# A change to a kernel

A Trainium2 kernel in raw Bass. Each change is traced through the code before it is run; then its result is given, and at the end why.

## The inputs

From the reference program:

~~~python
kernel_name = 'mk_decoder_postln_d4_seqx_r8_7c8a6e'
~~~

The reference program's inputs, by name, type and shape:

~~~text
x: float32 [32, 128, 128]
ctx_512: float32 [32, 77, 64]
L0_attn_Wq: float32 [128, 128]
L0_attn_Wk: float32 [128, 128]
L0_attn_Wv: float32 [128, 128]
L0_attn_Wo: float32 [128, 128]
L0_xattn_Wq: float32 [128, 128]
L0_xattn_bq: float32 [128]
L0_xattn_Wk: float32 [64, 128]
L0_xattn_bk: float32 [128]
L0_xattn_Wv: float32 [64, 128]
L0_xattn_bv: float32 [128]
L0_ffn_Wfc_s: float32 [128, 512]
L0_ffn_bfc_s: float32 [512]
L0_ffn_Wproj_s: float32 [512, 128]
L0_ffn_bproj_s: float32 [128]
L0_ffn_Wr: float32 [128, 8]
L0_ffn_Wfc: float32 [8, 128, 512]
L0_ffn_bfc: float32 [8, 512]
L0_ffn_Wproj: float32 [8, 512, 128]
L0_ffn_bproj: float32 [8, 128]
L1_attn_Wq: float32 [4, 128, 128]
L1_attn_Wk: float32 [4, 128, 128]
L1_attn_Wv: float32 [4, 128, 128]
L1_attn_Wo: float32 [4, 128, 128]
L1_attn_bo: float32 [4, 128]
L1_attn_ln1_g: float32 [4, 128]
L1_attn_ln1_b: float32 [4, 128]
L1_attn_W1: float32 [4, 128, 512]
L1_attn_b1: float32 [4, 512]
L1_attn_W2: float32 [4, 512, 128]
L1_attn_b2: float32 [4, 128]
L1_attn_ln2_g: float32 [4, 128]
L1_attn_ln2_b: float32 [4, 128]
L1_xattn_Wq: float32 [128, 128]
L1_xattn_Wkv: float32 [256, 64]
L1_xattn_Wo: float32 [128, 128]
L1_ffn_gate_w: float32 [8, 128]
L1_ffn_gate_b: float32 [8]
L1_ffn_w0: float32 [8, 256, 128]
L1_ffn_b0: float32 [8, 256]
L1_ffn_w1: float32 [8, 256, 128]
L1_ffn_b1: float32 [8, 256]
L1_ffn_w2: float32 [8, 128, 256]
L1_ffn_b2: float32 [8, 128]
L2_attn_Wq: float32 [128, 128]
L2_attn_bq: float32 [128]
L2_attn_Wk: float32 [128, 128]
L2_attn_bk: float32 [128]
L2_attn_Wv: float32 [128, 128]
L2_attn_bv: float32 [128]
L2_attn_Wo: float32 [128, 128]
L2_attn_bo: float32 [128]
L2_xattn_ln1_g: float32 [128]
L2_xattn_ln1_b: float32 [128]
L2_xattn_ln2_g: float32 [128]
L2_xattn_ln2_b: float32 [128]
L2_xattn_a1_wq: float32 [16, 128, 32]
L2_xattn_a1_wk: float32 [16, 128, 32]
L2_xattn_a1_wv: float32 [16, 128, 32]
L2_xattn_a1_li1_w: float32 [512, 128]
L2_xattn_a1_li1_b: float32 [128]
L2_xattn_a1_lnx_g: float32 [128]
L2_xattn_a1_lnx_b: float32 [128]
L2_xattn_a1_lny_g: float32 [128]
L2_xattn_a1_lny_b: float32 [128]
L2_xattn_a1_ln3_g: float32 [128]
L2_xattn_a1_ln3_b: float32 [128]
L2_xattn_a1_li2_w: float32 [128, 512]
L2_xattn_a1_li2_b: float32 [512]
L2_xattn_a1_li3_w: float32 [512, 128]
L2_xattn_a1_li3_b: float32 [128]
L2_xattn_a2_wq: float32 [16, 128, 32]
L2_xattn_a2_wk: float32 [16, 64, 32]
L2_xattn_a2_wv: float32 [16, 64, 32]
L2_xattn_a2_li1_w: float32 [512, 128]
L2_xattn_a2_li1_b: float32 [128]
L2_xattn_a2_lnx_g: float32 [128]
L2_xattn_a2_lnx_b: float32 [128]
L2_xattn_a2_lny_g: float32 [64]
L2_xattn_a2_lny_b: float32 [64]
L2_xattn_a2_ln3_g: float32 [128]
L2_xattn_a2_ln3_b: float32 [128]
L2_xattn_a2_li2_w: float32 [128, 512]
L2_xattn_a2_li2_b: float32 [512]
L2_xattn_a2_li3_w: float32 [512, 128]
L2_xattn_a2_li3_b: float32 [128]
L2_ffn_weight: float32 [128, 128]
L3_attn_W_q: float32 [128, 128]
L3_attn_b_q: float32 [128]
L3_attn_W_k: float32 [128, 128]
L3_attn_b_k: float32 [128]
L3_attn_W_v: float32 [128, 128]
L3_attn_b_v: float32 [128]
L3_attn_W_o: float32 [128, 128]
L3_attn_b_o: float32 [128]
L3_attn_rel_k_table: float32 [5, 8]
L3_attn_rel_v_table: float32 [5, 8]
L3_xattn_Wq: float32 [128, 128]
L3_xattn_bq: float32 [128]
L3_xattn_Wk: float32 [64, 128]
L3_xattn_bk: float32 [128]
L3_xattn_Wv: float32 [64, 128]
L3_xattn_bv: float32 [128]
L3_ffn_Wq: float32 [128, 128]
L3_ffn_Wk: float32 [128, 128]
L3_ffn_Wv: float32 [128, 128]
L3_ffn_Wo: float32 [128, 128]
L3_ffn_bo: float32 [128]
L3_ffn_Wr: float32 [128, 8]
L3_ffn_We1: float32 [8, 128, 512]
L3_ffn_be1: float32 [8, 512]
L3_ffn_We2: float32 [8, 512, 128]
L3_ffn_be2: float32 [8, 128]
L3_ffn_ln1_g: float32 [128]
L3_ffn_ln1_b: float32 [128]
L3_ffn_ln2_g: float32 [128]
L3_ffn_ln2_b: float32 [128]
~~~

## The kernel

This version passes the check below. Parts that the changes do not touch are left out, as marked.

~~~python
from contextlib import ExitStack
import concourse.bass as bass
from concourse import mybir
F32 = mybir.dt.float32
BF16 = mybir.dt.bfloat16
I32 = mybir.dt.int32
U32 = mybir.dt.uint32
ALU = mybir.AluOpType
ACT = mybir.ActivationFunctionType
AX_X = mybir.AxisListType.X
P = 128
BATCH = 32
CTX_LEN, CTX_DIM = 77, 64
CHAINS = 2
PER = 4
GROUP = CHAINS * PER
GROUPS = BATCH // GROUP
TOK = PER * P
CTOK = PER * CTX_LEN
# ... lines 20 to 24 left out
DEPTH = 4
SLOTS = 4
TOKENS = BATCH * P
ROW_BLOCK = 256
TILES = ROW_BLOCK // P
MOST = TOKENS // ROW_BLOCK
BLOCKS = 2 * TOKENS // ROW_BLOCK + EXPERTS - 1
ROWS = EXPERTS * TOKENS + TOKENS
# ... lines 33 to 38 stand in the diff
        out.append(("L0_attn_" + n, 128))
    for lv in ("L0", "L3"):
        out += [(lv + "_xattn_Wq", 128), (lv + "_xattn_Wk", 128), (lv + "_xattn_Wv", 128),
                (lv + "_xattn_bq", 1), (lv + "_xattn_bk", 1), (lv + "_xattn_bv", 1)]
    out += [("L0_ffn_Wr", EXPERTS), ("L0_ffn_b1", 4), ("L0_ffn_b2", 1)]
    for i in range(DEPTH):
        out += [(f"L1_{i}_{n}", 1) for n in ("bo", "ln1_g", "ln1_b", "ln2_g", "ln2_b", "b2")]
        out.append((f"L1_{i}_b1", 4))
# ... lines 47 to 52 left out
    for a in ("L2_a1_", "L2_a2_"):
        out += [(a + n, 1) for n in ("lnx_g", "lnx_b", "lny_g", "lny_b", "ln3_g", "ln3_b", "li1_b", "li3_b")]
        out.append((a + "li2_b", 4))
    out.append(("L2_ffn_W", 128))
# ... lines 57 to 66 left out
def expert_entries(glu):
    if glu:
        return [("w1", 256), ("w0", 256), ("w2", 256), ("b1", 2), ("b0", 2), ("b2", 128)]
    return [("W1", 512), ("W2", 512), ("b1", 4), ("b2", 128)]
def shared_pieces():
    out = {"L0_ffn_shared": [("L0_ffn_W1_s", 512), ("L0_ffn_W2_s", 512)]}
# ... lines 73 to 79 stand in the diff
        out[a + "_mlp"] = [(f"{a}_li{k}", 512) for k in (2, 3)]
    return out
def streamed():
    out, at = [], {}
    column = 0
    for name, entries in shared_pieces().items():
        at[name] = column
        column += columns(entries)[1]
# ... lines 88 to 98 stand in the diff
    for g in range(GROUPS):
        for i in range(DEPTH):
            piece(f"L1_{i}", g, [("proj", (tagged(f"L1_{i}", g), c)) for c in range(CHAINS)])
            piece(f"L1_{i}_mlp", g, [("proj", (tagged(f"L1_{i}_mlp", g), c)) for c in range(CHAINS)])
    blocks_of("L1_ffn", True)
    for g in range(GROUPS):
        for a in ("L2_a1", "L2_a2"):
            piece(a + "_qk", g, [("k_raw", (tagged(a, g), c, PER - 1)) for c in range(CHAINS)])
            piece(a + "_vo", g, [("proj", (tagged(a, g), c)) for c in range(CHAINS)])
            piece(a + "_mlp", g, [("proj", (tagged(a + "_mlp", g), c)) for c in range(CHAINS)])
    blocks_of("L3_ffn", False)
    return out
def columns(entries):
    at, out = 0, {}
    for name, n in entries:
        out[name] = (at, n)
        at += n
    return out, at
def tagged(name, g):
    return f"{name}#{g}"
# ... lines 119 to 121 left out
def sequence(part, g):
    seq = []
    X, ctx = f"x{g}", f"ctx{g}"
    def norm(name, src, after, dst, **k):
        seq.append(dict(kind="norm", name=name, src=src, after=after, dst=dst, eps=1e-5, g=None, add=None, behind=None,
                        centred=False) | k)
        return ("normed", name)
    def mha(name, src, after, res, dst, **k):
        seq.append(dict(kind="mha", name=name, src=src, after=after, res=res, dst=dst, D=8, nk=P, mask=None,
                        rope=False, rel=False, kv=None, kv_after=None, bias=False, bo=None, post=False,
                        linear=False, wipes=False, wiped=None) | k)
        return ("residual", name)
    def xattn(name, after):
        seq.append(dict(kind="xattn", name=name, src=X, after=after))
        return ("residual", name)
    def mlp(name, src, after, res, dst, adds, **k):
        seq.append(dict(kind="mlp", name=name, src=src, after=after, res=res, dst=dst, adds=adds) | k)
        return ("residual", name)
    def route(name, base, src, after, **k):
        seq.append(dict(kind="route", name=name, base=base, src=src, after=after, glu=False) | k)
    def combine(name, src):
        seq.append(dict(kind="combine", name=name, src=src))
        return ("residual", name)
    if part == 0:
        e = mha("L0_attn", X, ("x_loaded", ""), X, "u", mask="causal", rope=True)
        e = norm("L0_attn_ln", "u", e, X)
        e = xattn("L0_xattn", e)
        e = norm("L0_xattn_ln", "u", e, X, centred=True)
        route("L0_route", "L0_ffn", X, e, on="logits")
    elif part == 1:
        e = combine("L0_combine", X)
        e = norm("L0_ffn_ln", "u", e, X)
# ... lines 154 to 166 stand in the diff
    elif part == 2:
        e = combine("L1_combine", X)
        e = norm("L1_ffn_ln", "u", e, X)
        e = mha("L2_attn", X, e, X, "u", mask="causal", bias=True, bo="L2_attn_bo")
        e = norm("L2_attn_ln", "u", e, X, centred=True)
        e = norm("L2_ln1", X, e, "y", g="L2_ln1", centred=True)
        e = norm("L2_a1_lnx", "y", e, "hn", g="L2_a1_lnx", g2="L2_a1_lny", dst2="hn2")
        e = mha("L2_a1", "hn", e, "y", "z", D=32, kv="hn2", kv_after=e, post=True, bo="L2_a1_li1_b")
        e = norm("L2_a1_ln3", "z", e, "hn", g="L2_a1_ln3")
        e = mlp("L2_a1_mlp", "hn", e, "z", "y", ["y"], W1="L2_a1_li2", b1="L2_a1_li2_b", W2="L2_a1_li3",
                b2="L2_a1_li3_b")
        e = norm("L2_ln2", "y", e, "y", g="L2_ln2")
        e = norm("L2_a2_lnx", "y", e, "hn", g="L2_a2_lnx")
        c = norm("L2_a2_lny", ctx, ("ctx_loaded", "2"), "yc", g="L2_a2_lny", rows=CTX_DIM, cols=CTOK,
                 behind="L2_a2_lnx")
        e = mha("L2_a2", "hn", e, "y", "z", D=32, nk=CTX_LEN, kv="yc", kv_after=c, bo="L2_a2_li1_b", wipes=True)
        e = norm("L2_a2_ln3", "z", e, "hn", g="L2_a2_ln3")
        e = mlp("L2_a2_mlp", "hn", e, "z", "u", ["y", X], W1="L2_a2_li2", b1="L2_a2_li2_b", W2="L2_a2_li3",
                b2="L2_a2_li3_b")
        e = norm("L2_xattn_ln", "u", e, X)
        seq.append(dict(kind="linear", name="L2_ffn", src=X, after=e))
        e = norm("L2_ffn_ln", "u", ("residual", "L2_ffn"), X, centred=True)
        e = mha("L3_attn", X, e, X, "u", mask="far", rel=True, bias=True, bo="L3_attn_bo",
                wiped="L2_a2")
        e = norm("L3_attn_ln", "u", e, X, centred=True)
        e = xattn("L3_xattn", e)
        e = norm("L3_xattn_ln", "u", e, X, centred=True)
        e = mha("L3_ffn", X, e, X, "u", bo="L3_ffn_bo")
        e = norm("L3_ffn_ln1", "u", e, X, g="L3_ffn_ln1", eps=1e-6, centred=True)
        route("L3_route", "L3_ffn", X, e, on="probs")
    else:
        e = combine("L3_combine", X)
        e = norm("L3_ffn_ln2", "u", e, "u", g="L3_ffn_ln2", eps=1e-6, add="y")
        e = norm("L3_ffn_ln", "u", e, X)
    for st in seq:
        st["group"], st["part"] = g, part
        for k in ("name", "behind", "wiped", "W1", "W2"):
            if st.get(k):
                st[k] = tagged(st[k], g)
        for k in ("after", "kv_after"):
            if st.get(k):
                st[k] = (st[k][0], tagged(st[k][1], g))
    return seq
MIXTURES = [dict(kind="experts", name="L0_ffn", route="L0_route", combine="L0_combine", shared=True,
                 act=ACT.Gelu_apprx_tanh, glu=False),
            dict(kind="experts", name="L1_ffn", route="L1_route", combine="L1_combine", shared=False,
                 act=ACT.Silu, glu=True),
            dict(kind="experts", name="L3_ffn", route="L3_route", combine="L3_combine", shared=False,
                 act=ACT.Gelu, glu=False)]
def whole():
    out = []
    for part in range(len(MIXTURES) + 1):
        for g in range(GROUPS):
            out += sequence(part, g)
        if part < len(MIXTURES):
            out.append(MIXTURES[part])
    return out
SEQ = whole()
def segments(seq):
    out, combine, norms, prev = [], None, [], None
    for st in seq:
        if st["kind"] == "norm":
            norms.append(st)
# ... lines 230 to 236 left out
        out.append(dict(combine=combine, norms=norms, stage=st, prev=prev))
        st["hooks"], st["drained"] = (0, 0, 0, 0) if st.get("D") == 32 else (0, 0, 1), 0 if st.get("linear") else 3
# ... lines 239 to 241 left out
    out.append(dict(combine=combine, norms=norms, stage=None, prev=prev))
# ... lines 243 to 246 left out
    for _ in front:
# ... lines 248 to 252 left out
        for _ in range(2 * len(seg["norms"])):
# ... lines 254 to 256 left out
        for _ in range(2 * len(seg["norms"]) + (1 if seg["combine"] else 0) - 2):
# ... lines 258 to 264 left out
class Events:
# ... lines 266 to 274 left out
    def made(self, label, key, by=1):
        self.counts[label] = self.counts.get(label, 0) + by
        assert (label, key) not in self.seen, (label, key)
        self.seen[(label, key)] = self.counts[label]
        return self.sem(label), by
    def have(self, label, key):
        assert not self.known or (label, key) in self.known, (label, key)
        return self.sem(label), self.known.get((label, key), 1)
class Banks:
    def __init__(self, psum, rings):
        self.psum, self.rings, self.n, self.tenant, self.place = psum, rings, {}, {}, {}
    def take(self, ring, tile, freed_by):
        i = self.rings[ring][self.n.get(ring, 0) % len(self.rings[ring])]
        self.n[ring] = self.n.get(ring, 0) + 1
        before = self.tenant.get(i)
# ... lines 290 to 294 left out
def decoder(nc, io, known):
    small_at, small_cols = columns(small_entries())
    stream, big_at, block_at, slot_cols = streamed(), {}, {}, 0
    for i, p in enumerate(stream):
        p["slot"] = i % SLOTS
        slot_cols = max(slot_cols, p["width"])
        if p["block"]:
            block_at[p["block"]] = p["slot"]
        big_at |= {(name, p["group"]): (p["slot"], *where) for name, where in columns(p["entries"])[0].items()}
    slot_of = {p["name"]: p["slot"] for p in stream}
# ... lines 305 to 309 left out
    with ExitStack() as ctx:
        def sb(name, shape, dt=F32):
            return ctx.enter_context(nc.sbuf_tensor(name, shape, dt))
# ... lines 313 to 316 left out
        slots = [sb(f"slot{i}", [P, slot_cols]) for i in range(SLOTS)]
        def W(name, rows=P):
# ... lines 319 to 322 left out
            slot, o, n = big_at[name, g]
            return slots[slot][0:rows, o:o + n]
        def E(st, b, name):
            o, n = columns(expert_entries(st["glu"]))[0][name]
            return slots[block_at[st["name"], b]][:, o:o + n]
# ... lines 328 to 334 left out
        after_mask = sb("after_mask", [P, P])
        eps = {1e-5: sb("eps5", [P, 1]), 1e-6: sb("eps6", [P, 1])}
        tern = sb("tern", [P, P])
        tcol = sb("tcol", [P, 4])
        rel_col = sb("rel_col", [P, 6])
# ... lines 340 to 345 stand in the diff
        for n in ("u", "y", "hn", "hn2", "sq", "part", "q", "k", "oL1"):
            B[n] = [sb(f"{n}_{c}", [P, TOK]) for c in C]
        for g in range(GROUPS):
            B[f"x{g}"] = [sb(f"x{g}_{c}", [P, TOK]) for c in C]
            B[f"ctx{g}"] = B[f"ctx{g - 2}"] if g >= 2 else [sb(f"ctx{g}_{c}", [CTX_DIM, CTOK]) for c in C]
# ... lines 351 to 355 left out
        silu = [(B["hn"][c], B["hn2"][c]) for c in C]
# ... lines 357 to 382 left out
        lcol = [sb(f"lcol{c}", [P, 4 * PER * 4]) for c in C]
# ... lines 384 to 396 left out
        bcol = sb("bcol", [P, 5, EXPERTS])
        bsq = part[1][:, 0:EXPERTS * EXPERTS].rearrange("p (a b) -> p a b", a=EXPERTS)
        bsteps = part[0][:, 0:EXPERTS * MOST].rearrange("p (a b) -> p a b", a=EXPERTS)
        blist = part[1][:, EXPERTS * EXPERTS:EXPERTS * EXPERTS + 4 * BLOCKS].rearrange("p (i b) -> p i b", i=4)
        table = sb("table", [P, 2, BLOCKS], I32)
# ... lines 402 to 407 stand in the diff
        xturn = [qd[0][:, (4 + i) * ROW_BLOCK:(5 + i) * ROW_BLOCK] for i in range(2)]
        place = [qd[0][:, 6 * ROW_BLOCK + i * TILES:6 * ROW_BLOCK + (i + 1) * TILES] for i in range(3)]
        yrow = [qd[1][:, i * ROW_BLOCK:(i + 1) * ROW_BLOCK].rearrange("p (s d) -> p s d", s=TILES) for i in range(2)]
        px = [part[c][:, 0:CTOK].rearrange("p (s k) -> p s k", s=PER) for c in C]
# ... lines 412 to 420 left out
        with nc.Block() as block:
            @block.sync
            def _(sp):
                sp.dma_start(small[:], io["w_small"]).then_inc(w_small, 16)
            @block.gpsimd
            def _(pool):
# ... lines 427 to 436 left out
                for name, back in (("causal", 0), ("far", -2)):
                    keep(mask[name], ALU.is_ge, MASKED, back, -1, 1).then_inc(shaped, 1)
# ... lines 439 to 441 left out
                nc.gpsimd.memset(slots[SLOTS - 1][:], 0.0)
# ... lines 443 to 449 left out
            @block.vector
            def _(dve):
                step = [0]
                def link(ins):
                    step[0] += 1
                    ins.then_inc(setup_step, 1)
                    dve.wait_ge(setup_step, step[0])
# ... lines 457 to 466 left out
                link(nc.vector.tensor_reduce(tcol[:, 0:1], w, AX_X, ALU.add, apply_absolute_value=True))
                nc.vector.tensor_scalar(rel_col[:, 0:3], W("L3_rel_k"), W("L3_attn_bk"), None, ALU.add)
                nc.vector.tensor_scalar(rel_col[:, 3:6], W("L3_rel_v"), W("L3_rel_v")[:, 0:1], None, ALU.subtract)
# ... lines 470 to 497 left out
            def _(pe):
# ... lines 499 to 508 left out
        made, have = ev.made, ev.have
# ... lines 510 to 548 left out
        with nc.Block() as block:
            @block.tensor
            def _(pe):
# ... lines 552 to 554 left out
                def arrived(piece):
                    pe.wait_ge(*have(f"weights{slot_of[piece]}", piece))
# ... lines 557 to 575 left out
                def centre(st, c, ring, i):
# ... lines 577 to 582 left out
                    nc.tensor.matmul(b[0:rows, 0:w], (center if rows == P else center64)[:],
                                     B[st["src"]][c][0:rows, 0:w],
                                     start=True, stop=True).then_inc(*made("centred", (n, c)))
# ... lines 586 to 805 left out
                def xattn_head(st, c):
# ... lines 807 to 810 left out
                    pe.wait_ge(*input_of(("ctx_loaded", tagged(str(st["part"]), st["group"])), c))
# ... lines 812 to 882 left out
                        ins = nc.tensor.matmul(out, cols(B[st["src"]][c], s), W(st["base"] + "_Wr"), start=True,
                                               stop=True)
# ... lines 885 to 890 left out
                        ins = nc.tensor.transpose(cols(b, s), cols(B[st["src"]][c], s), ident[:])
# ... lines 892 to 1007 left out
                        nc.tensor.matmul(b[:, 0:TOK], tern[:], B[st["src"]][c][:], start=True,
                                         stop=True).then_inc(*made("proj", (st["name"], c)))
# ... lines 1010 to 1042 left out
            def _(act):
# ... lines 1044 to 1049 left out
                def square(st, c):
                    n, rows, w = st["name"], st.get("rows", P), st.get("cols", TOK)
                    act.wait_ge(*(input_of(st["after"], c) if st["centred"] else have("centred", (n, c))))
# ... lines 1053 to 1313 left out
            def _(dve):
                linked = [0]
                def link(ins):
                    linked[0] += 1
                    ins.then_inc(*made("vector_step", linked[0]))
                    dve.wait_ge(*have("vector_step", linked[0]))
                V = nc.vector
                def apply(st, c):
# ... lines 1322 to 1326 left out
                    if untagged(n)[0] == "L3_ffn_ln1":
                        dve.wait_ge(*have(f"kept{c}", (st["group"], c)))
# ... lines 1329 to 1339 left out
                    if st["add"]:
                        dve.wait_ge(*have(f"kept_back{c}", (st["group"], c)))
                        V.scalar_tensor_tensor(dst, dst, shift, B[st["add"]][c][:], ALU.add,
                                               ALU.add).then_inc(*made("normed", (n, c)))
                    else:
                        V.tensor_scalar(dst, dst, shift, None, ALU.add).then_inc(*made("normed", (n, c)))
                def mha_head(st, c):
# ... lines 1347 to 1375 left out
                    else:
                        for a in "qk":
# ... lines 1378 to 1387 left out
                            elif st["bias"]:
                                V.tensor_scalar(out, raw, W(f"{n}_b{a}"), None, ALU.add).then_inc(*made(a, (n, c)))
# ... lines 1390 to 1408 left out
                        V.tensor_scalar(B["hn"][c][:], raw, rel_col[:, 4:5], None, ALU.add)
# ... lines 1410 to 1428 left out
                def mha(st, second, then):
# ... lines 1430 to 1441 left out
                    def global_heads(c):
# ... lines 1443 to 1450 left out
                        V.tensor_tensor(lctx[c][:], lctx[c][:], W("lin_block", 64).unsqueeze(1)
                                        .to_broadcast([64, PER, 64]), ALU.mult).then_inc(*made("lin_ctx", (n, c)))
# ... lines 1453 to 1475 left out
                    def invert(t):
# ... lines 1477 to 1494 left out
                        if t == 0 and untagged(n)[0] == "L2_a1" and st["group"]:
                            for i in C:
                                dve.wait_ge(*have(f"scattered{i}", (tagged("L3_route", st["group"] - 1), i, 1, PER - 1)))
                        if D == 32:
                            ins = V.tensor_copy(out[:].rearrange("p j (r d) -> p j r d", r=4),
                                                inv[:].rearrange("p (r j) -> p j r", r=4).unsqueeze(3)
                                                .to_broadcast([P, 4, 4, 32]))
                        elif D == 16:
                            ins = V.tensor_copy(out[:, 0, 0:64].rearrange("p (r j d) -> p r j d", r=2, j=2),
                                                by_block[:, 0:2, 0:2].unsqueeze(3).to_broadcast([P, 2, 2, 16]))
                        else:
                            for i, a in enumerate([inv[:]] + [nearexp[t % 2][:, i, :] for i in range(per_feature(st) - 1)]):
                                ins = V.tensor_copy(out[:, i, :].rearrange("p (h d) -> p h d", h=HEADS),
                                                    a.unsqueeze(2).to_broadcast([P, HEADS, P // HEADS]))
                        ins.then_inc(*made("wide", (n, c, s)))
                    def untangle(t):
                        c, s = items[t]
                        for r in blocks(st):
# ... lines 1513 to 1519 left out
                            if st["post"]:
                                ins = V.tensor_tensor(out, raw, after_mask[:].unsqueeze(1).to_broadcast([P, J, P]), ALU.mult)
# ... lines 1522 to 1525 left out
                    def context(t):
# ... lines 1527 to 1531 left out
                        if st["rel"]:
                            v_own, v_before = cols(B["hn2"][c], s), cols(B["hn"][c], s)
# ... lines 1534 to 1549 left out
                    def add_residual(c):
                        b = banks.where(("proj", n, c))[:, 0:TOK]
                        dve.wait_ge(*have("proj", (n, c)))
                        if st["bo"]:
                            bo = out_bias[untagged(n)[0]][:] if untagged(n)[0] in out_bias else W(st["bo"])
                            V.scalar_tensor_tensor(B[st["dst"]][c][:], b, bo, B[st["res"]][c][:], ALU.add,
                                                   ALU.add).then_inc(*made("residual", (n, c)))
# ... lines 1557 to 1563 stand in the diff
                            step(second)
                        if t == st["drained"]:
                            drain(second)
                        if st["linear"] and t in (0, 4):
                            global_softmax(t // 4)
# ... lines 1569 to 1576 left out
                        if t != 1 and t != 3:
                            drain(late[0].get(t, iter(())))
# ... lines 1579 to 1586 left out
                def xattn_head(st, c):
                    n = st["name"]
                    for a, N in (("q", TOK), ("k", CTOK)):
                        dve.wait_ge(*have(a + "_raw", (n, c)))
                        V.tensor_scalar(B[a][c][:, 0:N], banks.where((a + "_raw", n, c))[:, 0:N], W(f"{n}_b{a}"), None,
                                        ALU.add).then_inc(*made(a, (n, c)))
                    yield
                def xattn(st, second, then):
                    n = st["name"]
                    for c in C:
# ... lines 1597 to 1599 left out
                        V.tensor_reduce(xcol[c][:, 0, :], banks.where(("xscores", n, c))[:, 0:CTOK]
                                        .rearrange("p (s k) -> p s k", s=PER), AX_X, ALU.max, negate=True
                                        ).then_inc(*made("xmax", (n, c)))
                    for c in C:
                        dve.wait_ge(*have("xexp", (n, c)))
                        link(V.tensor_reduce(xcol[c][:, 1, :], px[c], AX_X, ALU.add))
                        link(V.reciprocal(xcol[c][:, 2, :], xcol[c][:, 1, :]))
                        V.tensor_tensor(px[c], px[c], xcol[c][:, 2, :].unsqueeze(2).to_broadcast([P, PER, CTX_LEN]), ALU.mult
# ... lines 1608 to 1612 left out
                def mlp(st, second, then):
                    n = st["name"]
                    drain(second)
                    for c in C:
# ... lines 1617 to 1619 left out
                        if not st["adds"]:
                            V.scalar_tensor_tensor(dst, b, W(st["b2"]), B[st["res"]][c][:], ALU.add, ALU.add
                                                   ).then_inc(*made("residual", (n, c)))
                            continue
                        V.scalar_tensor_tensor(part[c][:], b, W(st["b2"]), B[st["res"]][c][:], ALU.add, ALU.add
# ... lines 1625 to 1635 left out
                def route_head(st, c):
# ... lines 1637 to 1641 left out
                    if st["on"] == "probs":
                        link(V.tensor_reduce(top, raw, AX_X, ALU.max))
                        V.tensor_tensor(first, raw, bc(top), ALU.subtract).then_inc(*made("logits_in", (n, c)))
# ... lines 1645 to 1655 left out
                def choose(st, c):
# ... lines 1657 to 1696 left out
                    V.tensor_tensor(k[6], k[0], k[2], ALU.subtract).then_inc(*made("gate_gap", (n, c)))
                    yield
                def number(st, c):
# ... lines 1700 to 1708 left out
                    begun(V.tensor_tensor(T[5], raw[:, 0:PER * EXPERTS].rearrange("p (s e) -> p s e", s=PER),
                                          carry[:, q].unsqueeze(1).to_broadcast(wide), ALU.add))
# ... lines 1711 to 1719 left out
                    begun(V.tensor_reduce(rank[:, q], gtmp[c][:, 6:8], AX_X, ALU.add))
# ... lines 1721 to 1726 left out
                def divide(st, c):
                    n, g = st["name"], st["group"]
# ... lines 1729 to 1744 left out
                def route(st, second, then):
                    if st["group"] == 0:
# ... lines 1747 to 1760 left out
                def list_blocks(st):
                    last = tagged(st["route"], GROUPS - 1)
                    count, nb, upto, shift = (bcol[:, i] for i in range(4))
                    square = [P, EXPERTS, EXPERTS]
# ... lines 1765 to 1770 stand in the diff
                                         W("steps").unsqueeze(1).to_broadcast(stepped), ALU.is_gt))
                    link(V.tensor_reduce(nb, bsteps, AX_X, ALU.add))
                    link(V.tensor_tensor(sq, nb.unsqueeze(1).to_broadcast(square),
                                         W("upto").rearrange("p (a b) -> p a b", a=EXPERTS), ALU.mult))
                    link(V.tensor_reduce(upto, sq, AX_X, ALU.add))
                    link(V.tensor_tensor(shift, upto, nb, ALU.subtract))
                    link(V.scalar_tensor_tensor(shift, shift, float(ROW_BLOCK), W("expert_base"), ALU.mult, ALU.subtract))
                    number = W("block_number")
                    link(V.tensor_tensor(btmp[:, 0], upto.unsqueeze(1).to_broadcast(many),
                                         number.unsqueeze(2).to_broadcast(many), ALU.is_le))
                    link(V.tensor_reduce(blist[:, 0], btmp[:, 0], AX_X, ALU.add))
                    link(V.tensor_scalar(blist[:, 0], blist[:, 0], float(EXPERTS - 1), None, ALU.min))
                    link(V.tensor_tensor(btmp[:, 1], blist[:, 0].unsqueeze(2).to_broadcast(many),
                                         W("expert_number").unsqueeze(1).to_broadcast(many), ALU.is_equal))
                    link(V.tensor_tensor(btmp[:, 1], btmp[:, 1], shift.unsqueeze(1).to_broadcast(many), ALU.mult))
                    link(V.tensor_reduce(blist[:, 1], btmp[:, 1], AX_X, ALU.add))
                    link(V.scalar_tensor_tensor(blist[:, 2], number, float(ROW_BLOCK), blist[:, 1], ALU.mult, ALU.subtract))
                    link(V.tensor_tensor(btmp[:, 1], blist[:, 0].unsqueeze(2).to_broadcast(many),
                                         W("expert_number").unsqueeze(1).to_broadcast(many), ALU.is_equal))
                    link(V.tensor_tensor(btmp[:, 1], btmp[:, 1], carry[:, ALL].unsqueeze(1).to_broadcast(many), ALU.mult))
                    link(V.tensor_reduce(blist[:, 3], btmp[:, 1], AX_X, ALU.add))
                    link(V.tensor_tensor(blist[:, 3], blist[:, 3], blist[:, 2], ALU.subtract))
                    tiles = [P, BLOCKS, TILES]
                    inside = W("in_block").unsqueeze(1).to_broadcast(tiles)
                    link(V.tensor_tensor(held[:, 0], blist[:, 3].unsqueeze(2).to_broadcast(tiles), inside, ALU.is_gt))
                    link(V.tensor_scalar(held[:, 1], held[:, 0], -1.0, 1.0, ALU.mult, ALU.add))
                    sink = btmp[:, 0].rearrange("p b e -> p (b e)")[:, 0:BLOCKS * TILES].rearrange("p (b s) -> p b s", b=BLOCKS)
                    link(V.scalar_tensor_tensor(sink, number.unsqueeze(2).to_broadcast(tiles), float(ROW_BLOCK), inside,
# ... lines 1799 to 1802 left out
                def experts(st, second, then):
                    n = st["name"]
                    drain(second)
                    if st["shared"]:
                        for i in range(ALL + 1):
# ... lines 1808 to 1818 left out
                            if i:
                                g, c = groups_chains[i - 1]
                                dve.wait_ge(*have("shared_raw", (n, g, c)))
                                V.scalar_tensor_tensor(B[f"x{g}"][c][:], banks.where(("shared_raw", n, g, c))[:, 0:TOK],
                                                       W("L0_ffn_b2"), B[f"x{g}"][c][:], ALU.add, ALU.add
                                                       ).then_inc(*made("shared", (n, g, c)))
# ... lines 1825 to 1913 left out
            def _(pool):
                linked, summed = [0], []
                def link(ins):
                    linked[0] += 1
                    ins.then_inc(*made("pool_step", linked[0]))
                    pool.wait_ge(*have("pool_step", linked[0]))
                def mha(st):
                    n = st["name"]
                    if summed_by_pool(st, 0):
                        for t, (c, s) in enumerate(items):
# ... lines 1924 to 1931 left out
                            width = 64 if nk == P else 32
# ... lines 1933 to 1949 left out
                def scatter(st):
                    n = st["name"]
                    for c in C:
                        q = st["group"] * CHAINS + c
                        pool.wait_ge(*have("row", (n, c)))
                        for i in range(2):
# ... lines 1956 to 1963 left out
                            if i == 0:
                                pool.wait_ge(*have("to_row", (n, c)))
                                if st["group"] == 0 and st["base"] == "L0_ffn" and c == 0:
                                    pool.wait_ge(*have("rows_zeroed", ZEROING - 1))
                            for s in S:
                                nc.gpsimd.indirect_dma_start(
                                    io["expert_rows"], bass.IndirectOffsetOnAxis(ap=to_row[c][:, i, s:s + 1], axis=0),
                                    numbered[c][s // 2][:, s % 2, :], None).then_inc(*made(f"scattered{c}", (n, c, i, s), 16))
                def hand_back(st):
                    n = st["name"]
                    for k in range(BLOCKS):
                        pool.wait_ge(*have("dest", (n, k)))
                        pool.wait_ge(*have("rows", (n, k)))
                        for s in range(TILES):
                            nc.gpsimd.indirect_dma_start(
                                io["pair_rows"], bass.IndirectOffsetOnAxis(ap=dest[:, k % 2, s:s + 1], axis=0),
                                yrow[k % 2][:, s, :], None).then_inc(*made(f"placed{k % 2}", (n, k, s), 16))
                for st in seq:
                    if st["kind"] == "mha":
                        mha(st)
                    elif st["kind"] == "route":
                        scatter(st)
                    elif st["kind"] == "experts":
                        hand_back(st)
            @block.sync
            def _(sp):
                def load(g):
                    for c in C:
                        sp.dma_start(B[f"x{g}"][c][:], io["x"][:, g * GROUP * P + c * TOK:g * GROUP * P + (c + 1) * TOK]
                                     ).then_inc(*made(f"x_loaded{c}_{g}", (tagged("", g), c), 16))
                def load_context(use):
                    part, g = divmod(use, GROUPS)
                    for c in C:
                        if use >= 2:
                            before, h = divmod(use - 2, GROUPS)
                            sp.wait_ge(*have("v_raw", (tagged(("L0_xattn", "L1_xattn", "L3_xattn")[before], h), c)))
                        at = g * GROUP * CTX_LEN + c * CTOK
                        sp.dma_start(B[f"ctx{g}"][c][:], io["ctx"][:, at:at + CTOK]
                                     ).then_inc(*made(f"ctx_loaded{c}_{g % 2}", (tagged(str(part), g), c), 16))
                def load_weights(i, p):
                    if i >= SLOTS:
                        for event in stream[i - SLOTS]["freed"]:
                            sp.wait_ge(*have(*event))
                    elif p["slot"] == SLOTS - 1:
                        sp.wait_ge(*have("rows_zeroed", ZEROING - 1))
                    if p["block"]:
                        name, k = p["block"]
                        row = sp.value_load(table[0:1, 0, k:k + 1], min_val=0, max_val=(EXPERTS - 1) * P)
# ... lines 2012 to 2019 stand in the diff
                        sp.wait_ge(*have("xturn_raw", (name, k - 2)))
                    if k >= 2:
                        sp.wait_ge(*have("place", (name, k - 2)))
                    sp.dma_start(xblock[k % 2], io["expert_rows"][bass.ds(row, ROW_BLOCK), :].rearrange("(s p) d -> p s d", p=P)
                                 ).then_inc(*made(f"block_loaded{k % 2}", (name, k), 16))
                def take_back(st, g):
                    for c in C:
                        q = g * CHAINS + c
                        if g:
                            sp.wait_ge(*have("proj", (tagged(st["combine"], g - 1), c)))
                        elif c == 0:
                            for k in (BLOCKS - 2, BLOCKS - 1):
                                sp.wait_ge(*have(f"placed{k % 2}", (st["name"], k, TILES - 1)))
                        sp.dma_start(back[c][:].rearrange("p i s d -> p (i s) d"),
                                     io["pair_rows"][2 * q * TOK:2 * (q + 1) * TOK, :].rearrange("(t p) d -> p t d", p=P)
                                     ).then_inc(*made(f"gathered{c}", (tagged(st["combine"], g), c), 16))
                def kept_back(g):
                    for c in C:
                        if g:
                            sp.wait_ge(*have("normed", (tagged("L3_ffn_ln2", g - 1), c)))
                        sp.wait_ge(*have(f"kept{c}", (g, c)))
                        sp.dma_start(B["y"][c][:], io["kept"][:, (g * CHAINS + c) * TOK:(g * CHAINS + c + 1) * TOK]
                                     ).then_inc(*made(f"kept_back{c}", (g, c), 16))
                load(0)
                load_context(0)
                for i in range(ZEROING):
                    n = ROWS // ZEROING
                    sp.dma_start(io["expert_rows"][i * n:(i + 1) * n, :].rearrange("(p r) d -> p (r d)", p=P),
                                 slots[SLOTS - 1][:, 0:n // P * ROW]).then_inc(*made("rows_zeroed", i, 16))
# ... lines 2049 to 2054 stand in the diff
                    contexts[tagged("L2_a2_vo", g + 1)] = (2 * GROUPS + g + 2,)
                returns = {tagged("L1_1_mlp", 0): (MIXTURES[0], 0), tagged("L2_a2_qk", 0): (MIXTURES[1], 0)}
                for g in range(1, GROUPS):
                    returns[tagged("L1_2", g - 1)] = (MIXTURES[0], g)
                    returns[tagged("L2_a2_vo", g - 1)] = (MIXTURES[1], g)
                for i, p in enumerate(stream):
                    if p["block"] and p["block"][1] == 0:
# ... lines 2062 to 2067 stand in the diff
                    if p["block"]:
                        name, k = p["block"]
                        if k == 0:
                            for c in C:
                                sp.wait_ge(*have(f"scattered{c}", (last, c, 1, PER - 1)))
# ... lines 2073 to 2080 left out
                for g in range(GROUPS):
# ... lines 2082 to 2084 left out
                    for c in C:
                        sp.wait_ge(*have("normed", (tagged("L3_ffn_ln", g), c)))
                        sp.dma_start(io["out"][:, g * GROUP * P + c * TOK:g * GROUP * P + (c + 1) * TOK], B[f"x{g}"][c][:]
                                     ).then_inc(*made(f"stored{c}", (g, c), 16))
                for c in C:
                    sp.wait_ge(*have(f"stored{c}", (GROUPS - 1, c)))
# ... lines 2091 to 2095 left out
def pack(entries, parts):
    import numpy as np
    at, n = columns(entries)
    out = np.zeros((P, n), np.float32)
    for name, (o, w) in at.items():
# ... lines 2101 to 2146 left out
    for a, src in (("L2_a1_", "L2_xattn_a1_"), ("L2_a2_", "L2_xattn_a2_")):
# ... lines 2148 to 2159 left out
def lay_out_experts(i):
# ... lines 2161 to 2169 left out
    for e in range(EXPERTS):
        out["w_L0_ffn"].append(pack(plain, {"W1": i["L0_ffn_Wfc"][e], "W2": deep(i["L0_ffn_Wproj"][e]),
                                            "b1": col(i["L0_ffn_bfc"][e]), "b2": by_column(i["L0_ffn_bproj"][e])}))
        out["w_L1_ffn"].append(pack(expert_entries(True), {
            "w1": i["L1_ffn_w1"][e].T, "w0": i["L1_ffn_w0"][e].T, "w2": deep(i["L1_ffn_w2"][e].T),
            "b1": col(i["L1_ffn_b1"][e]), "b0": col(i["L1_ffn_b0"][e]), "b2": by_column(i["L1_ffn_b2"][e])}))
        out["w_L3_ffn"].append(pack(plain, {"W1": i["L3_ffn_We1"][e], "W2": deep(i["L3_ffn_We2"][e]),
                                            "b1": col(i["L3_ffn_be1"][e]), "b2": by_column(i["L3_ffn_be2"][e])}))
# ... lines 2178 to 2203 left out
def kernel(**inputs):
# ... lines 2205 to 2214 left out
    arrays["w_stream"] = pack([x for entries in shared_pieces().values() for x in entries], parts)
    arrays |= lay_out_experts(i)
    def program(known):
        nc = bacc.Bacc("TRN2", target_bir_lowering=False, num_devices=1)
# ... lines 2219 to 2224 stand in the diff
    _, counted = program({})
    nc, final = program(counted.seen)
    assert final.seen == counted.seen
    got = run_bass_kernel_spmd(nc, [{"in_" + n: a for n, a in arrays.items()}], core_ids=[0]).results[0]["out"]
    return np.ascontiguousarray(got.reshape(P, BATCH, P).transpose(1, 2, 0))
~~~

## The check

Each version is built for the chip and then run in the instruction-level simulator with its race detector on. The run must end, and the outputs must be finite and agree with the reference within bounds. A version can fail by a data race, a semaphore race, a deadlock, NaN or inf, wrong values, a read of memory that it has not written, or a refusal by the build. The simulator fills memory that was never written with NaN and refuses most reads of bytes that still belong to an earlier tile.

## Change 1, to the kernel above

~~~diff
--- before.py
+++ after.py
@@ -33,6 +33,8 @@
 ZEROING = 36
 ROW = P + 1
 PAIRS = 2 * TOKENS
+OUT_COLS = 128 + 512
+OUTS = {}
 def small_entries():
     out = []
     for n in ("Wq", "Wqs", "Wk", "Wks", "Wv", "Wo"):
@@ -73,7 +75,9 @@
     for i in range(DEPTH):
         out[f"L1_{i}"] = [(f"L1_{i}_Wq", 64), (f"L1_{i}_Wk", 64), (f"L1_{i}_Wlin", 128), (f"L1_{i}_Wv", 128),
                           (f"L1_{i}_Wo", 128)]
+        OUTS[f"L1_{i}"] = (128, i * OUT_COLS)
         out[f"L1_{i}_mlp"] = [(f"L1_{i}_W1", 512), (f"L1_{i}_W2", 512)]
+        OUTS[f"L1_{i}_mlp"] = (512, i * OUT_COLS + 128)
     for a in ("L2_a1", "L2_a2"):
         out[a + "_qk"] = [(f"{a}_w{k}", 512) for k in "qk"]
         out[a + "_vo"] = [(f"{a}_wv", 512), (f"{a}_li1", 512)]
@@ -88,11 +92,11 @@
     def piece(name, g, freed):
         entries = shared_pieces()[name]
         out.append(dict(name=tagged(name, g), group=g, entries=entries, column=at[name], width=columns(entries)[1],
-                        freed=freed, block=None))
+                        freed=freed, block=None, outs=OUTS.get(name)))
     def blocks_of(name, glu):
         width = columns(expert_entries(glu))[1]
         for b in range(BLOCKS):
-            out.append(dict(name=f"{name}_b{b}", group=None, entries=[], column=0, width=width, block=(name, b),
+            out.append(dict(name=f"{name}_b{b}", group=None, entries=[], column=0, width=width, block=(name, b), outs=None,
                             freed=[("rows", (name, b))]))
     piece("L0_ffn_shared", 0, [("shared", ("L0_ffn", GROUPS - 1, c)) for c in range(CHAINS)])
     blocks_of("L0_ffn", False)
@@ -154,13 +158,13 @@
         for i in range(DEPTH):
             n = f"L1_{i}"
             y = X if i == 0 else "y"
-            e = norm(n + "_ln1", y, e, "hn", g=n + "_ln1", centred=i == 0)
+            e = norm(n + "_ln1", y, e, "hn", g=n + "_ln1", centred=True)
             e = mha(n, "hn", e, y, "y", D=16, mask="causal", linear=True, bo=n + "_bo")
-            e = norm(n + "_ln2", "y", e, "hn", g=n + "_ln2")
+            e = norm(n + "_ln2", "y", e, "hn", g=n + "_ln2", centred=True)
             last = i == DEPTH - 1
             e = mlp(n + "_mlp", "hn", e, "y", "u" if last else "y", [X] if last else [],
                     W1=n + "_W1", b1=n + "_b1", W2=n + "_W2", b2=n + "_b2")
-        e = norm("L1_attn_ln", "u", e, X)
+        e = norm("L1_attn_ln", "u", e, X, centred=True)
         e = mha("L1_xattn", X, e, X, "u", nk=CTX_LEN, kv=ctx, kv_after=("ctx_loaded", "1"))
         e = norm("L1_xattn_ln", "u", e, X, centred=True)
         route("L1_route", "L1_ffn", X, e, on="logits", glu=True)
@@ -340,6 +344,7 @@
         const_v = sb("const_v", [P, 2])
         centred_weights = ["L0_xattn_Wv", "L1_xattn_Wo", "L2_attn_Wo", "L3_attn_Wo", "L3_xattn_Wv", "L3_ffn_Wo"]
         centred_biases = ["L2_attn_bo", "L3_attn_bo", "L0_xattn_bv", "L3_xattn_bv", "L3_ffn_bo"]
+        centred_biases += [f"L1_{i}_{b}" for i in range(DEPTH) for b in ("bo", "b2")]
         wmean = sb("wmean", [P, len(centred_weights) + 1])
         out_bias = {n: sb("out_bias_" + n, [P, 1]) for n in ("L2_attn", "L3_attn")}
         B = {}
@@ -402,6 +407,7 @@
         before = sb("before", [P, P], BF16)
         onesb = sb("onesb", [P, P], BF16)
         back = [sb(f"back{c}", [P, 2, PER, P]) for c in C]
+        outs = [t[:].rearrange("p i s d -> p (i s d)")[:, 0:OUT_COLS] for t in back]
         btmp = back[0][:].rearrange("p i s d -> p (i s d)")[:, 0:2 * BLOCKS * EXPERTS] \
             .rearrange("p (i b e) -> p i b e", i=2, b=BLOCKS)
         xblock = [qd[0][:, i * TILES * ROW:(i + 1) * TILES * ROW].rearrange("p (s d) -> p s d", s=TILES) for i in range(2)]
@@ -1557,7 +1563,17 @@
                         else:
                             V.tensor_tensor(B[st["dst"]][c][:], b, B[st["res"]][c][:], ALU.add
                                             ).then_inc(*made("residual", (n, c)))
+                    def centre_outs(i):
+                        w = outs[i % 2].rearrange("p (m d) -> p m d", d=P)
+                        mean = lcol[0][:, 0:OUT_COLS // P]
+                        dve.wait_ge(*have("outs_loaded", i))
+                        link(V.tensor_reduce(mean, w, AX_X, ALU.add))
+                        link(V.tensor_scalar(mean, mean, 1.0 / P, None, ALU.mult))
+                        V.tensor_tensor(w, w, mean.unsqueeze(2).to_broadcast([P, OUT_COLS // P, P]), ALU.subtract
+                                        ).then_inc(*made("outs_centred", i))
                     for t in range(GROUP + 2):
+                        if n in (tagged("L0_attn", 0), tagged("L0_attn", 1)) and t in (4, 5):
+                            centre_outs(2 * st["group"] + t - 4)
                         if t < GROUP:
                             row_max(t)
                         for _ in range(st["hooks"].count(t)):
@@ -1765,6 +1781,8 @@
                     sq = bsq
                     many = [P, BLOCKS, EXPERTS]
                     dve.wait_ge(*have("rank", (last, CHAINS - 1)))
+                    if st["shared"]:
+                        dve.wait_ge(*have("outs_kept", DEPTH - 1))
                     link(V.tensor_tensor(count, carry[:, ALL], W("expert_base"), ALU.subtract))
                     stepped = [P, EXPERTS, MOST]
                     link(V.tensor_tensor(bsteps, count.unsqueeze(2).to_broadcast(stepped),
@@ -2012,8 +2030,28 @@
                         src = io["w_" + name][bass.ds(row, P), :]
                     else:
                         src = io["w_stream"][:, p["column"]:p["column"] + p["width"]]
+                    if p["outs"]:
+                        own, at = p["width"] - p["outs"][0], p["outs"][1]
+                        sp.dma_start(slots[p["slot"]][:, 0:own], src[:, 0:own]
+                                     ).then_inc(*made(f"weights{p['slot']}", p["name"] + "_in", 16))
+                        sp.dma_start(slots[p["slot"]][:, own:p["width"]], io["w_outs"][:, at:at + p["outs"][0]]
+                                     ).then_inc(*made(f"weights{p['slot']}", p["name"], 16))
+                        return
                     sp.dma_start(slots[p["slot"]][:, 0:p["width"]], src
                                  ).then_inc(*made(f"weights{p['slot']}", p["name"], 16))
+                def load_outs(i):
+                    if i >= 2:
+                        sp.wait_ge(*have("outs_kept", i - 2))
+                    for p in stream:
+                        if p["name"] in (tagged(f"L1_{i}", 0), tagged(f"L1_{i}_mlp", 0)):
+                            n, at = p["outs"][0], p["outs"][1] - i * OUT_COLS
+                            end = p["column"] + p["width"]
+                            sp.dma_start(outs[i % 2][:, at:at + n], io["w_stream"][:, end - n:end]
+                                         ).then_inc(*made("outs_loaded", i if at else ("o", i), 16))
+                def keep_outs(i):
+                    sp.wait_ge(*have("outs_centred", i))
+                    sp.dma_start(io["w_outs"][:, i * OUT_COLS:(i + 1) * OUT_COLS], outs[i % 2]
+                                 ).then_inc(*made("outs_kept", i, 16))
                 def load_rows(name, k):
                     row = sp.value_load(table[0:1, 1, k:k + 1], min_val=0, max_val=ROWS - ROW_BLOCK)
                     if k >= 2:
@@ -2049,6 +2087,14 @@
                 load_context(1)
                 for g in range(1, GROUPS):
                     load(g)
+                load_outs(0)
+                load_outs(1)
+                keep_outs(0)
+                keep_outs(1)
+                load_outs(2)
+                load_outs(3)
+                keep_outs(2)
+                keep_outs(3)
                 contexts = {tagged("L0_ffn_shared", 0): (2, 3, 4, 5), tagged("L1_3_mlp", GROUPS - 1): (8, 9)}
                 for g in range(2):
                     contexts[tagged("L1_2", g + 1)] = (GROUPS + g + 2,)
@@ -2062,6 +2108,8 @@
                         st = next(st for st in MIXTURES if st["name"] == p["block"][0])
                         sp.wait_ge(*have("listed", st["name"]))
                         last = tagged(st["route"], GROUPS - 1)
+                    if p["name"] == tagged("L1_0", 0):
+                        sp.wait_ge(*have("outs_kept", DEPTH - 1))
                     load_weights(i, p)
                     for use in contexts.get(p["name"], ()):
                         load_context(use)
@@ -2219,6 +2267,7 @@
         io = {n: nc.dram_tensor("in_" + n, a.shape, F32, kind="ExternalInput").ap() for n, a in arrays.items()}
         io["out"] = nc.dram_tensor("out", (P, BATCH * P), F32, kind="ExternalOutput").ap()
         io["expert_rows"] = nc.dram_tensor("expert_rows", (ROWS, ROW), F32, kind="Internal").ap()
+        io["w_outs"] = nc.dram_tensor("w_outs", (P, DEPTH * OUT_COLS), F32, kind="Internal").ap()
         io["kept"] = nc.dram_tensor("kept", (P, BATCH * P), F32, kind="Internal").ap()
         io["pair_rows"] = nc.dram_tensor("pair_rows", (PAIRS + BLOCKS * ROW_BLOCK, P), F32, kind="Internal").ap()
         return nc, decoder(nc, io, known)
~~~

### Trace

1. The diff, in order.
- Constants: `OUT_COLS = 640` and `OUTS`, holding (512 or 128 columns, offset).
- `shared_pieces`, `piece`, `blocks_of`: a new field `outs`.
- `sequence`: the L1 norms `ln1`, `ln2` and `L1_attn_ln` become `centred=True`.
- `centred_biases` gains 8 names.
- `outs`: two views of 640 columns over `back[0]` and `back[1]`.
- `centre_outs` on the Vector engine: uses `outs`, `lcol[0]`, semaphores `outs_loaded` and `outs_centred`.
- `list_blocks`: a wait on `outs_kept`.
- `load_weights`: two DMAs per L1 piece, the second from DRAM `w_outs`.
- `load_outs` and `keep_outs` on sync: semaphores `outs_loaded` and `outs_kept`.
- Sync order: eight new calls, and a wait before `L1_0#0`.
- `w_outs`: a new DRAM tensor of (128, 2560).

2. Shapes. `L1_i` ends with `Wo`, 128 columns, and `L1_i_mlp` ends with `W2`, 512 columns. For i=0 the offsets are 0 and 128; for i=3 they are 1920 and 2048, ending at 2560, the width of `w_outs`. `back[c]` has 2*4*128 = 1024 columns, so 640 fit. `mean` takes 640/128 = 5 of the 64 columns of `lcol[0]`. In `load_outs`, `at` becomes 0 or 128 after subtracting `i * OUT_COLS`, and `end - n:end` picks the last columns of the piece. These agree.

3. Arithmetic. Does removing the row mean of each 128 block centre the output? The stationary operand's columns are output features, so subtracting the mean over d makes every output sum to zero over features. Residual `y` starts from X, which a norm without gain left centred, and adds centred projections plus biases. `L1_i_bo` and `L1_i_b2` are in `centred_biases`. The loop that consumes that list is in lines left out. The last block adds `y` and X, both centred, into `u`. The printed part of the algebra holds.

4. Who writes `back` first? `load_outs(0)` and `load_outs(1)` write it with nothing earlier printed. `btmp` lies in `back[0]`; `list_blocks` for `L0_ffn` waits `have("outs_kept", DEPTH - 1)`, whose value is 4*16 = 64, all keep DMAs. `take_back` comes later on sync, at `L1_1_mlp#0`, after the wait before `L1_0#0`. That reuse is ordered.

5. DRAM `w_outs`. The reads start with `L1_0#0`, behind `sp.wait_ge(*have("outs_kept", DEPTH - 1))`, value 64. Every later L1 piece follows on the same sync stream, so the data has landed before any read is issued.

6. The split weight DMA. `weights{slot}` receives 16 under `_in` and 16 under the name. `arrived(piece)` waits for the name's total, which includes both. The next load into the slot waits for the `freed` events, which follow that consumption. No wait takes the intermediate value.

7. Can sync block for ever? `keep_outs(0)` needs `outs_centred` 0, made in `L0_attn#0` at t=4, and `keep_outs(1)` needs t=5. Indices 2 and 3 come in `L0_attn#1` at t=4 and 5: `2 * 1 + t - 4`. Before these calls sync has issued the loads of x, of contexts 0 and 1, and the zeroing. Group 0's L0 stages and `L0_attn#1` read resident `small` weights and, of those two contexts, only context 0. No cycle shows.

8. `outs_loaded` counted by hand. The stream has `L1_i#0` before `L1_i_mlp#0`, so `made("outs_loaded", i if at else ("o", i), 16)` gives:
- ("o",0) = 16, 0 = 32,
- ("o",1) = 48, 1 = 64,
- ("o",2) = 80, 2 = 96,
- ("o",3) = 112, 3 = 128.
The label is `outs_loaded`, one semaphore for both buffers.

9. Is `dve.wait_ge(*have("outs_loaded", 0))`, value 32, met only by load 0? Sync runs `load_outs(0)` then `load_outs(1)` with no wait between, since `if i >= 2` is false for both. Four DMAs, worth 64, are thus in flight on one semaphore. The Trainium skill, page "DMA: Bandwidth & Descriptors", states that completion is not FIFO per issuing engine and that with two DMAs in flight on one semaphore a wait for the first can pass through the other's increments. For instance partial increments of all four DMAs can together make 32 while the `W2` part of `outs[0]` is still arriving. `tensor_reduce(mean, w, ...)` would then read columns 128 to 639 too early. Issue order on sync does not close this.

10. Does something earlier hold the Vector engine until all loads are done? `centre_outs(0)` sits at t=4 of `L0_attn#0`; the waits before it concern, among others, q, k and scores. None printed concerns load 1. For x and ctx the passing code names one semaphore per buffer in flight, `x_loaded{c}_{g}` and `ctx_loaded{c}_{g % 2}`; `rows_zeroed` is shared by 36 DMAs, but the printed waits on it take only the last value. `outs_loaded` breaks both habits.

11. `outs_kept`: keep 0 = 16, 1 = 32, 2 = 48, 3 = 64. `keep_outs(0)` and `keep_outs(1)` are issued, then `load_outs(2)` waits for 16. Both stores may be in flight, and either one's increments can meet 16. If keep 1's increments help to meet it, `load_outs(2)` can be issued before keep 0 is complete. `load_outs(3)` waits for 32, with only those two issued, which is a full total and sound. The wait for 64 is sound too.

12. Second pair of loads: 2 and 3 are issued with only the wait for keep 1 between them, which says nothing of load 2. The wait for 96 in `centre_outs(2)` can again be met by a mix with load 3.

13. `outs_centred` comes from one engine by single steps, and `lcol[0]` is written behind `link` waits. The second `centre_outs` overwrites `mean` after the previous subtraction, with a waited `link` instruction of the Vector engine in between. No fault stands out there.

14. Weighing. Shapes, sums, DRAM order and reuse of `back` hold. The shared counters `outs_loaded` (values 32 and 96) and `outs_kept` (value 16) have waits that different DMAs can meet, on every build, whatever the timing. The data hazard on `outs` is only its consequence. The forecast is that the race detector reports a semaphore race, first at `outs_loaded` with value 32.

Verdict before the run: it fails with a semaphore race (chance of passing: 13 in 100).

### Result

The version failed with a semaphore race.

~~~text
SemaphoreRace: DVE (I-40978) waits for semaphore $161 outs_loaded >= 32, which can be met by SP (I-59588) (incremented it to 16), SP (I-59589) (incremented it to 32) and also by SP (I-59590) (incremented it to 48), SP (I-59591) (incremented it to 64): on hardware the wait may pass after either.
~~~

## Trying a fix

Step 9 found it: SP's increments to 16 and 32 are `load_outs(0)`, those to 48 and 64 `load_outs(1)`; DVE's 32 accepts either. Steps 11 and 12 name the sibling waits, on `outs_kept` and for 96. Each buffer needs its own load and store counters.

~~~diff
--- before.py
+++ after.py
@@ -1567,5 +1567,5 @@
                         w = outs[i % 2].rearrange("p (m d) -> p m d", d=P)
                         mean = lcol[0][:, 0:OUT_COLS // P]
-                        dve.wait_ge(*have("outs_loaded", i))
+                        dve.wait_ge(*have(f"outs_loaded{i % 2}", i))
                         link(V.tensor_reduce(mean, w, AX_X, ALU.add))
                         link(V.tensor_scalar(mean, mean, 1.0 / P, None, ALU.mult))
@@ -1783,5 +1783,6 @@
                     dve.wait_ge(*have("rank", (last, CHAINS - 1)))
                     if st["shared"]:
-                        dve.wait_ge(*have("outs_kept", DEPTH - 1))
+                        for j in (DEPTH - 2, DEPTH - 1):
+                            dve.wait_ge(*have(f"outs_kept{j % 2}", j))
                     link(V.tensor_tensor(count, carry[:, ALL], W("expert_base"), ALU.subtract))
                     stepped = [P, EXPERTS, MOST]
@@ -2042,5 +2043,5 @@
                 def load_outs(i):
                     if i >= 2:
-                        sp.wait_ge(*have("outs_kept", i - 2))
+                        sp.wait_ge(*have(f"outs_kept{i % 2}", i - 2))
                     for p in stream:
                         if p["name"] in (tagged(f"L1_{i}", 0), tagged(f"L1_{i}_mlp", 0)):
@@ -2048,9 +2049,9 @@
                             end = p["column"] + p["width"]
                             sp.dma_start(outs[i % 2][:, at:at + n], io["w_stream"][:, end - n:end]
-                                         ).then_inc(*made("outs_loaded", i if at else ("o", i), 16))
+                                         ).then_inc(*made(f"outs_loaded{i % 2}", i if at else ("o", i), 16))
                 def keep_outs(i):
                     sp.wait_ge(*have("outs_centred", i))
                     sp.dma_start(io["w_outs"][:, i * OUT_COLS:(i + 1) * OUT_COLS], outs[i % 2]
-                                 ).then_inc(*made("outs_kept", i, 16))
+                                 ).then_inc(*made(f"outs_kept{i % 2}", i, 16))
                 def load_rows(name, k):
                     row = sp.value_load(table[0:1, 1, k:k + 1], min_val=0, max_val=ROWS - ROW_BLOCK)
@@ -2110,5 +2111,6 @@
                         last = tagged(st["route"], GROUPS - 1)
                     if p["name"] == tagged("L1_0", 0):
-                        sp.wait_ge(*have("outs_kept", DEPTH - 1))
+                        for j in (DEPTH - 2, DEPTH - 1):
+                            sp.wait_ge(*have(f"outs_kept{j % 2}", j))
                     load_weights(i, p)
                     for use in contexts.get(p["name"], ()):
~~~

Each load counter now reaches 32, then 64; the second pair starts only after the store of that buffer, which follows its centring. Each store counter reaches 16, then 32, and both final waits ask for both totals. Two more semaphores are needed. The remaining risk is a second fault in left-out lines, such as other uses of `lcol[0]` or the bias centring; a pass is likely. Chance of passing: 82 in 100.

The patched version passed the check.

The run confirms that one load counter and one store counter per buffer close the race; the version was not run on a chip. This is a cure: no load or store is held back that was not held before, and the centring is whole. The price is two more semaphores. The store half had raised no message of its own, so no run tested it alone. No other printed wait needs the same mending.

## Why change 1 failed

Completion is not FIFO per issuing engine, so a wait at a partial total of a semaphore shared by DMAs in flight does not say which of them landed. The rule comes from the Trainium skill's DMA page. Here the two increments of `load_outs(1)` are ordered neither after DVE's wait for 32 nor after the two of `load_outs(0)` that the wait counts.

Before the change these loads did not exist, and the first printed writer of `back` is `list_blocks` through `btmp`.

A chip could be harmed too: that page records stale data on trn2 in one test program with two DMAs in flight on one semaphore, so `tensor_reduce` could read columns of `outs[0]` not yet landed (not run here).

The trace in hindsight. The forecast of the trace was right. Steps 8 and 9 decided it, and their counts hold against the message.

Steps 3, 7 and 10 rest partly on left-out lines: the loop over `centred_biases`, and the stage bodies before `centre_outs`. The pass of the patched version supports step 3's algebra and step 7's finding of no deadlock in the simulator.

Steps 11 and 12 named further faults: `outs_kept` at 16 and `outs_loaded` at 96. The message names neither. The patched version has neither: keep 0 and keep 1 now count on different semaphores, as do loads 2 and 3.

To carry over. When DMAs that can be in flight together share a semaphore, take each wait on it and list the increments that the wait does not count. Each of them must be ordered after the wait, or after the increments that the wait counts; one that is ordered after neither can help to meet the wait. A semaphore for each buffer in flight takes such increments away, and holding the later DMA back until the wait has passed would do so too.
